# A change to a kernel

A Trainium2 kernel in raw Bass. Each change is traced through the code before it is run; then its result is given, and at the end why.

## The inputs

The reference program's inputs, by name, type and shape:

~~~text
L0_attn_X: float32 [4, 512, 256]
L0_attn_ln_g: float32 [256]
L0_attn_ln_b: float32 [256]
L0_attn_Wq: float32 [256, 256]
L0_attn_bq: float32 [256]
L0_attn_Wk: float32 [256, 256]
L0_attn_bk: float32 [256]
L0_attn_Wv: float32 [256, 256]
L0_attn_bv: float32 [256]
L0_attn_Wo: float32 [256, 256]
L0_attn_bo: float32 [256]
L0_ffn_Wg: float32 [16, 256]
L0_ffn_W1: float32 [16, 176, 256]
L0_ffn_W2: float32 [16, 256, 176]
L0_ffn_W3: float32 [16, 176, 256]
L0_ffn_W1s: float32 [352, 256]
L0_ffn_W2s: float32 [256, 352]
L0_ffn_W3s: float32 [352, 256]
L0_c: float32 [4, 256]
L0_wmod: float32 [256, 1536]
L1_attn_W_in: float32 [1024, 256]
L1_attn_conv_w: float32 [512, 1, 4]
L1_attn_conv_b: float32 [512]
L1_attn_W_out: float32 [256, 512]
L1_attn_W_mlp1: float32 [1024, 256]
L1_attn_W_mlp2: float32 [256, 1024]
L1_ffn_gate_w: float32 [2, 256]
L1_ffn_w_gate: float32 [2, 1024, 256]
L1_ffn_w_up: float32 [2, 1024, 256]
L1_ffn_w_down: float32 [2, 256, 1024]
L1_c: float32 [4, 256]
L1_wmod: float32 [256, 1536]
~~~

## The kernel

This version passes the check below. Parts that the changes do not touch are left out, as marked.

~~~python
# ... lines 1 to 3 stand in the diff
F32 = mybir.dt.float32
F32R = mybir.dt.float32r
I32 = mybir.dt.int32
BF16 = mybir.dt.bfloat16
ALU = mybir.AluOpType
ACT = mybir.ActivationFunctionType
AX_X = mybir.AxisListType.X
P = 128
D = 256
DM = D // P
B, T = 4, 512
NT = B * T // P
TT = T // P
HEADS, DH = 16, 16
QUADS = HEADS // 4
# ... lines 19 to 22 left out
REGION, ROW = B * T + P, D + 2
# ... lines 24 to 31 left out
MLP_T = 4 * D // P
MASKED = -3.0e38
SA, CA, GA, SB, CB, GB = range(6)
def f32(ap):
    return ap.bitcast(F32)
# ... lines 37 to 40 left out
def wait(eng, sem, n):
    if not isinstance(n, int) or n > 0:
        eng.wait_ge(sem, n)
def wavefront(*stages):
    for step in range(B + max(lag for lag, _ in stages)):
        for lag, stage in stages:
            if 0 <= step - lag < B:
                stage(step - lag)
class Chain:
    def __init__(self, eng, sem, start=0):
        self.eng, self.sem, self.n = eng, sem, start
    def link(self, ins):
        ins.then_inc(self.sem, 1)
        self.n = self.n + 1
        return self.n
    def wait(self, n=None):
        self.eng.wait_ge(self.sem, self.n if n is None else n)
class Core:
    def __init__(self, nc, ctx):
        self.nc, self.ctx, self.sems = nc, ctx, []
        sb, dram = self.sb, self.dram
# ... lines 62 to 68 left out
        self.mod_rows = dram("mod_rows", [len(ROW_SETS), B, 2 * D])
        self.later, self.onesb = sb("later", [P, P], BF16), sb("onesb", [P, P], BF16)
        self.rows_out = [self.lasting_sem(f"rows_out{i}") for i in range(len(ROW_SETS))]
# ... lines 72 to 74 left out
    def sb(self, name, shape, dt, ctx=None, side="left"):
        return (ctx or self.ctx).enter_context(self.nc.sbuf_tensor(name, shape, dt, side=side))
    def dram(self, name, shape):
        return self.nc.dram_tensor(name, shape, F32, kind="Internal").ap()
    def sem(self, name):
        sem = self.nc.alloc_semaphore(name=name)
        self.sems.append(sem)
        return sem
    def lasting_sem(self, name):
        return self.nc.alloc_semaphore(name=name)
# ... lines 85 to 88 left out
ROW_SETS = ((0, SA, CA), (0, SB, CB), (0, CB, GB), (1, SA, CA), (1, GA, SB), (1, CB, GB))
def row_set(k, i, parts=slice(0, 2)):
    return k.mod_rows[i, :, parts.start * D:parts.stop * D].partition_broadcast(P)
def row_stats(own, dve, src, stats, mv):
    for t in range(TT):
        own.link(dve.bn_stats(stats[:, t, :], src(t)))
    own.wait()
# ... lines 96 to 101 stand in the diff
    with ExitStack() as c:
# ... lines 103 to 131 stand in the diff
        row_done, rows_in = S("row_done"), [S(f"rows_in{b}") for b in range(B)]
        par_in, w_in, w_hi, w_lo, own_dve, bq_done = S("par_in"), S("w_in"), S("w_hi"), S("w_lo"), S("dve"), S("bq_done")
# ... lines 134 to 137 left out
        q_ready, q_done, qlo_done = S("q_ready"), S("q_done"), S("qlo_done")
        v_ready, vf_done, vhi_done, vlo_done = S("v_ready"), S("vf_done"), S("vhi_done"), S("vlo_done")
        q_out, v_out = heads.q_out, heads.v_out
# ... lines 141 to 149 stand in the diff
                tiles = slice(b * TT, (b + 1) * TT)
                sp.dma_start(k.X[:, tiles], x.rearrange("(t p) d -> p t d", p=P)[:, tiles]).then_inc(x_in[b], 16)
            sp.dma_start(wm[:, 1], wmod[1].rearrange("(m p) n -> p m n", p=P)).then_inc(wm_in[1], 16)
            sp.wait_ge(row_done, 1)
            sp.dma_start(k.mod_rows[0], row[:, 0, :]).then_inc(k.rows_out[0], 16)
            sp.dma_start(gb[:], ln_gb).then_inc(par_in, 16)
            sp.dma_start(bq[:], bqk).then_inc(par_in, 16)
            sp.wait_ge(k.rows_out[0], 16)
            for b in range(B):
                sp.dma_start(rows0[:, b:b + 1, :], k.mod_rows[0, b:b + 1, :].partition_broadcast(P)).then_inc(rows_in[b], 16)
# ... lines 160 to 162 left out
            sp.dma_start(bv[:], bv_row.partition_broadcast(P)).then_inc(par_in, 16)
            def store(b):
                for j in range(4):
# ... lines 166 to 185 stand in the diff
            own.link(pool.memset(k.maskb[:], 0.0))
            own.link(pool.memset(k.later[:], -1.0))
# ... lines 188 to 198 left out
            def root(i):
                def stage(b):
                    pool.wait_ge(var_ready[i], b + 1)
                    pool.tensor_tensor(rs[:, i, b], var[:, i, b], k.mhalf[:, 0:TT], ALU.pow).then_inc(root_done[i], 1)
                return stage
# ... lines 204 to 229 stand in the diff
                if b < 2:
                    for i in (FIRST_LAYER[1:], SECOND_LAYER)[b]:
                        act.wait_ge(row_ready, i + 1)
                        act.activation(row[:, i, :], k.PS[0:B, 2 + i, :], ACT.Copy).then_inc(evicted, 1)
                    act.wait_ge(cols_ready, b + 1)
                    first, last = COL_PARTS[b][0], COL_PARTS[b][-1]
                    act.activation(k.modc[:, b, first:last + 1].rearrange("p c m b -> p (c m b)"),
                                   cols[:, b, DM * first:DM * (last + 1)].rearrange("p j b -> p (j b)"), ACT.Copy).then_inc(evicted, 1)
            def weights(b):
                if b == 0:
                    act.wait_ge(w_in, 48)
                    act.activation(whi[:], wst[:], ACT.Copy).then_inc(w_hi, 1)
# ... lines 242 to 252 left out
            first_norm = normalize(0, lambda b, t: k.X[:, b * TT + t, :], lambda b, t: xh[:, b % 2, t, :],
                                   lambda b: wait(act, xh_used, b - 1), xh_done)
            second_norm = normalize(1, lambda b, t: h[:, b % 2, t, :], lambda b, t: hn[:, t, :],
                                    lambda b: wait(act, hT_ready, b * DM), hn_ready)
            def columns(b):
                if b >= 2:
                    act.wait_ge(v_ready, (b - 1) * 2)
                for m in range(DM):
                    act.wait_ge(hf_done, b * DM + m + 1)
                    act.activation(hhi[:, b % 2, m, :], k.PS[:, m, :], ACT.Identity, scale=gb[:, 0, m:m + 1],
                                   bias=gb[:, 1, m:m + 1]).then_inc(hhi_done, 1)
# ... lines 264 to 292 stand in the diff
                own.link(dve.scalar_tensor_tensor(out=a, in0=v, scalar=-1.0, in1=v, op0=ALU.mult, op1=ALU.max))
# ... lines 294 to 298 left out
            def finish_columns(l):
                if CB in COL_PARTS[l]:
                    own.link(dve.tensor_scalar(k.modc[:, l, CB], k.modc[:, l, CB], 1.0, None, ALU.add))
                for part in (GA, GB):
                    if part in COL_PARTS[l]:
                        gate(k.modc[:, l, part], sgn[:, 0:DM * B].rearrange("p (m b) -> p m b", m=DM),
                             mag[:, 0:DM * B].rearrange("p (m b) -> p m b", m=DM))
            def finish_rows(i):
                for n, part in enumerate(ROW_SETS[i][1:]):
                    half = row[:, i, n * D:(n + 1) * D]
                    if part in (CA, CB):
# ... lines 310 to 313 left out
                dve.sem_inc(row_done, 1)
# ... lines 315 to 332 left out
            dve.sem_inc(row_done, 1)
# ... lines 334 to 348 left out
            def times_row(b):
# ... lines 350 to 353 left out
                dve.tensor_tensor(h[:, b % 2], xh[:, b % 2], row0(b, CA), ALU.mult).then_inc(xh_used, 1)
# ... lines 355 to 358 left out
            def columns(b):
                if b == 0:
                    dve.wait_ge(par_in, 48)
                for m in range(DM):
                    dve.wait_ge(hT_ready, b * DM + m + 1)
                    wait(dve, hlo_done, (b - 1) * DM + m + 1)
                    dve.tensor_scalar(hf[:, m, :], k.PS[:, m, :], gb[:, 0, m:m + 1], gb[:, 1, m:m + 1], ALU.mult, ALU.add).then_inc(hf_done, 1)
            def split_weights(b):
                if b == 0:
                    dve.wait_ge(w_hi, 1)
                    dve.tensor_tensor(wlo[:], wst[:], f32(whi[:]), ALU.subtract).then_inc(w_lo, 1)
            def lo(b):
                if b >= 2:
                    dve.wait_ge(v_ready, (b - 1) * 2)
                for m in range(DM):
                    dve.wait_ge(hhi_done, b * DM + m + 1)
                    dve.wait_ge(hf_done, b * DM + m + 1)
                    dve.tensor_tensor(hlo[:, b % 2, m, :], hf[:, m, :], f32(hhi[:, b % 2, m, :]), ALU.subtract).then_inc(hlo_done, 1)
            def values(b):
# ... lines 378 to 380 left out
                for g in range(2):
                    dve.wait_ge(v_ready, b * 2 + g + 1)
                    dve.tensor_tensor(vf[:, 2 * g:2 * g + 2, :], k.PS[:, 6 + g, :].rearrange("p (t d) -> p t d", t=2),
# ... lines 384 to 391 stand in the diff
                for i, (layer, first, _) in enumerate(ROW_SETS):
                    if layer == l:
                        for m in range(DM):
                            last = pe.matmul(k.PS[0:B, 2 + i, :], scT[:, l, m, :], wm[:, l, m, first * D:(first + 2) * D],
                                             start=(m == 0), stop=(m == DM - 1))
                        last.then_inc(row_ready, 1)
                for part in COL_PARTS[l]:
                    for j in (DM * part, DM * part + 1):
                        for m in range(DM):
                            last = pe.matmul(cols[:, l, j, :], wm[:, l, m, j * P:(j + 1) * P], scT[:, l, m, :],
                                             start=(m == 0), stop=(m == DM - 1))
                last.then_inc(cols_ready, 1)
            def columns(b):
                if b == 0:
                    pe.wait_ge(own_pool, 9)
                    pe.wait_ge(evicted, len(ROW_SETS) + 1)
                    pe.wait_ge(row_done, 1)
# ... lines 409 to 415 left out
            def queries(j):
                def stage(b):
                    if j == 0 and b == 0:
                        pe.wait_ge(w_lo, 1)
                    if j == 0:
                        pe.wait_ge(hlo_done, (b + 1) * DM)
                    if b:
                        pe.wait_ge(q_done, ((b - 1) * 4 + j + 1) * 2)
                    i, m = j // 2, j % 2
                    for d in range(DM):
                        last = split3(pe, k.PS[:, 2 + j, :], whi[:, i, d, m * P:(m + 1) * P], wlo[:, i, d, m * P:(m + 1) * P],
                                      hhi[:, b % 2, d, :], hlo[:, b % 2, d, :], d == 0, d == DM - 1)
                    last.then_inc(q_ready, 1)
                return stage
            def values(b):
                if b:
                    pe.wait_ge(vf_done, b * 2)
                for g in range(2):
                    for t in (2 * g, 2 * g + 1):
                        out = k.PS[:, 6 + g, (t % 2) * D:(t % 2 + 1) * D]
                        for d in range(DM):
                            last = split3(pe, out, hhi[:, b % 2, d, t * P:(t + 1) * P], hlo[:, b % 2, d, t * P:(t + 1) * P],
# ... lines 438 to 443 stand in the diff
    def __init__(self, k, c):
        self.k = k
        self.Q4 = [k.sb(f"Q4_{u}", [P, 2, T], F32R, c, "right") for u in range(2)]
        self.K4 = [k.sb(f"K4_{u}", [P, 4, T], F32R, c, "right") for u in range(2)]
        self.V4 = [k.sb(f"V4_{u}", [P, TT, 4, P], F32R, c, "right") for u in range(2)]
        self.zeroed = k.sem("zeroed")
        self.k_in, self.q_in, self.v_in = ([k.sem(f"{n}_in{u}") for u in range(2)] for n in "kqv")
        self.q_out, self.v_out = [k.sem(f"q_out{j}") for j in range(4)], k.sem("v_out")
    def wait_stored(self, eng, b):
        for j in range(4):
            eng.wait_ge(self.q_out[j], (b + 1) * 32)
        eng.wait_ge(self.v_out, (b + 1) * 16)
    def zero(self, pool):
# ... lines 457 to 464 stand in the diff
                sp.dma_start(f32(self.K4[u][r + 32 * dup:r + 32 * dup + 32, s, :]), src).then_inc(self.k_in[u], 16)
            src = self.k.q_parts[b, q, s]
            sp.dma_start(f32(self.Q4[u][r:r + 32, s // 2, :]), src.rearrange("a r t -> (a r) t")).then_inc(self.q_in[u], 16)
            for dup in range(2):
                sp.dma_start(f32(self.Q4[u][r + 32 + 16 * dup:r + 48 + 16 * dup, s // 2, :]), src[1 - dup]).then_inc(self.q_in[u], 16)
    def load_values(self, sp, b, q, u):
        for s in range(4):
            sp.dma_start(f32(self.V4[u][:, :, s, 32 * s:32 * s + 32]),
                         self.k.v_parts[b].rearrange("t p h d -> p t h d")[:, :, q * 4 + s, :]).then_inc(self.v_in[u], 16)
class OutputWeights:
    def __init__(self, k, c):
        self.st, self.w_in = k.sb("wo_st", [P, QUADS, D], F32, c), k.sem("wo_in")
    def load(self, sp, wo):
        for dup in range(2):
# ... lines 479 to 489 stand in the diff
        nmax = k.sb("nmax", [P, 4, TT], F32, c)
# ... lines 491 to 493 left out
        S = lambda n: k.sem("a2_" + n)
# ... lines 495 to 497 left out
        block = c.enter_context(nc.Block())
        INV, TRANS, LO, VALUES = 1, 2, 3, 4
# ... lines 500 to 508 stand in the diff
                    heads.load_keys(sp, b, qp * 2 + u, u)
                for u in range(2):
                    sp.wait_ge(av_done, it * 8 - 4 + 4 * u)
                    heads.load_values(sp, b, qp * 2 + u, u)
            pair(1, 0, 1)
            heads.wait_stored(sp, B - 1)
            out_weights.load(sp, wo)
            with sp.Fori(1, B) as b:
                pair(b * 2, b, 0)
# ... lines 518 to 523 stand in the diff
                    pool.tensor_tensor(carry[:, e:e + 1], rinv[:, e % 4, 0:1], rinv[:, e % 4, 0:1], ALU.mult)
                    for i in range(TT):
                        w = P * (i + 1)
                        pool.tensor_scalar(PR[:, e % 4, i, 0:w], PR[:, e % 4, i, 0:w], rinv[:, e % 4, i:i + 1], 1.0,
                                           ALU.mult, ALU.mult).then_inc(norm_done, 1)
        def loop(eng, body):
            body(0, lambda e, lag: e >= lag)
            with eng.Fori(1, ITERS) as it:
# ... lines 532 to 534 left out
        def _(pe):
            def body(it, on):
                for e in range(8):
# ... lines 538 to 559 left out
                    def values():
# ... lines 561 to 567 left out
                        for j in (0, 1, 3, 2):
                            w = T - P * j
                            for part, pt in enumerate((PThi, PTlo)):
                                ins = pe.matmul(O[:, P * j:T], V4[u][:, j, s, :], pt[:, ge % 2, PT_AT[j]:PT_AT[j] + w],
                                                start=(s == 0 and j == 0 and part == 0), stop=(s == 3 and j == 2 and part == 1))
# ... lines 573 to 576 left out
                    if on(e, VALUES):
                        values()
                    if on(e, 0):
                        scores(TT - 1)
# ... lines 581 to 586 stand in the diff
            def body(it, on):
                for e in range(8):
# ... lines 589 to 596 left out
                    def hi(n):
# ... lines 598 to 602 left out
                        act.activation(PThi[:, e % 2, at:at + w], k.PS[:, 4 + n, 0:w], ACT.Copy).then_inc(hi_done, 1)
# ... lines 604 to 606 left out
                    if on(e, VALUES) and (e - VALUES) % 4 == 3:
                        q = it * 2 + (0 if e == 7 else -1)
                        act.wait_ge(av_done, (q + 1) * 4)
                        if isinstance(q, int) and q == 0:
                            heads.wait_stored(act, B - 1)
                        act.activation(OT[0][:, q, :], O, ACT.Copy).then_inc(o_hi, 1)
# ... lines 613 to 616 left out
                    if on(e, 0):
                        exponential(TT - 1)
# ... lines 619 to 624 stand in the diff
            def body(it, on):
                for e in range(8):
# ... lines 627 to 630 left out
                    def lo(n):
# ... lines 632 to 636 left out
                        dve.tensor_tensor(PTlo[:, (e - LO) % 2, at:at + w], k.PS[:, 4 + n, 0:w], f32(PThi[:, (e - LO) % 2, at:at + w]),
                                          ALU.subtract).then_inc(lo_done, 1)
# ... lines 639 to 653 left out
                    if on(e, VALUES) and (e - VALUES) % 4 == 3:
                        q = it * 2 + (0 if e == 7 else -1)
                        dve.wait_ge(o_hi, q + 1)
# ... lines 657 to 662 stand in the diff
        self.sorted = k.dram("r_sorted", [L0_EXPERTS * REGION + L0_EXPERTS * P, ROW])
        self.results = k.dram("r_results", [(L0_TOPK * NT + Y_LANES) * P, D])
# ... lines 665 to 669 left out
def attention_output_and_dispatch(k, OT, out_weights, bo_col, d, gate_w, shared_w, weights):
    nc = k.nc
    E, K = L0_EXPERTS, L0_TOPK
# ... lines 673 to 676 left out
    with ExitStack() as c:
        n = lambda s: f"o_{s}"
        sb = lambda name, shape, dt=F32: k.sb(n(name), [P] + shape, dt, c)
        wst = out_weights.st
        whi, wlo = sb("whi", [QUADS, D], F32R), sb("wlo", [QUADS, D], F32R)
# ... lines 682 to 703 left out
        sg, hf = sb("sg", [2, T]), sb("hf", [2, T])
        sst = sg[:].rearrange("p i t -> p (i t)")[:, 0:WS]
        hhi, hlo = sb("hhi", [2, T], F32R), sb("hlo", [2, T], F32R)
        S = lambda s: k.sem(n(s))
# ... lines 708 to 715 left out
        slots_done, w_done, row_done = S("slots_done"), S("w_done"), S("row_done")
# ... lines 717 to 719 left out
        block = c.enter_context(nc.Block())
        SMALL = k.PS[:, 3, :]
        logits, before, total = SMALL[:, 0:TT * 2 * E], SMALL[:, 128:128 + E * TT], SMALL[:, 192:192 + E]
# ... lines 723 to 747 left out
        def _(sp):
            sp.dma_start(bo[:], bo_col).then_inc(b_in, 16)
            sp.dma_start(gst[:], gate_w).then_inc(g_in, 16)
            sp.dma_start(rows_sb[:], row_set(k, 1, slice(0, 1))).then_inc(rows_in, 16)
            sp.dma_start(rows_cb[:], row_set(k, 1, slice(1, 2))).then_inc(rows_in, 16)
            for f in range(F):
                if f:
                    sp.wait_ge(s_lo, f)
                sp.dma_start(sst, shared_w[f]).then_inc(s_in, 16)
            for e in range(W_LANES):
                weights.load(sp, e)
            sp.wait_ge(fill_set, 2)
            sp.dma_start(d.sorted[E * REGION:].rearrange("(n p) e -> p n e", p=P),
                         fill[:].unsqueeze(1).to_broadcast([P, E, ROW])).then_inc(d.filled, 16)
            sp.wait_ge(rows_done, 1)
            for e in range(E):
                row = sp.value_load(fill_row[0:1, e:e + 1], min_val=0, max_val=E * REGION)
                sp.dma_start(d.sorted[bass.ds(row, P), :], fill[:]).then_inc(d.filled, 16)
            sp.wait_ge(d.filled, 16 * (E + 1))
        @block.gpsimd
        def _(pool):
# ... lines 769 to 785 left out
            def root(b):
                if b < B:
                    pool.wait_ge(var_ready, b + 1)
                    pool.tensor_tensor(rs[:, b % 2], var[:, b % 2], k.mhalf[:, 0:TT], ALU.pow).then_inc(root_done, 1)
            def scatter(b, t):
                pool.wait_ge(row_done, (b * TT + t + 1) * 2)
# ... lines 792 to 806 left out
        def _(act):
            act.wait_ge(out_weights.w_in, 8 * 16)
            act.activation(whi[:], wst[:], ACT.Copy).then_inc(w_split, 1)
            act.wait_ge(b_done, 1)
            act.wait_ge(g_in, 16)
            act.activation(g2[:, :, 0, :], gst[:], ACT.Copy).then_inc(g_hi, 1)
            def shared_weights(b):
                if b < F:
                    act.wait_ge(s_in, 16 * (b + 1))
                    act.activation(shi[:, b, :], sst, ACT.Copy).then_inc(s_hi, 1)
# ... lines 817 to 823 left out
            def columns(b):
                for m in range(DM):
                    act.wait_ge(hT_ready, b * DM + m + 1)
                    act.activation(columns_of(0, b, m), k.PS[:, 6 + m, :], ACT.Copy).then_inc(hhi_done, 1)
# ... lines 828 to 830 left out
            def make_rows(t):
                def stage(b):
# ... lines 833 to 837 left out
                    act.activation(hrow[:, t, :, 0:D], h[:, b % 2, t, :].unsqueeze(1).to_broadcast([P, K, D]), ACT.Copy).then_inc(row_done, 1)
                    act.activation(hrow[:, t, :, D:ROW], tail[:, at], ACT.Copy).then_inc(row_done, 1)
# ... lines 840 to 844 left out
            def high(i):
                act.wait_ge(f_done, i + 1)
                wait(act, down_done, i - 1)
                act.activation(hhi[:, i % 2, :], hf[:, i % 2, :], ACT.Copy).then_inc(fhi_done, 1)
            def shared_result(b):
# ... lines 850 to 854 left out
                for m in range(DM):
                    act.activation(yf[:, b % 2, m, :], k.PS[:, 4 + m, :], ACT.Copy, scale=k.modc[:, 0, GB, m, b:b + 1]).then_inc(yf_done, 1)
# ... lines 857 to 866 left out
        def _(dve):
# ... lines 868 to 1004 left out
        def _(pe):
# ... lines 1006 to 1093 left out
def routed_experts(k, d, weights):
    nc = k.nc
    N, E = L0_BLOCKS, L0_EXPERTS
    UP = 2 * L0_FF
    WR = RoutedWeights.WIDTH
    with ExitStack() as c:
        sb = lambda name, shape, dt=F32: k.sb("r_" + name, [P] + shape, dt, c)
        whi, wlo = sb("whi", [E, WR], F32R), sb("wlo", [E, WR], F32R)
# ... lines 1102 to 1104 left out
        hhi, hlo = sb("hhi", [2, 2 * P], F32R), sb("hlo", [2, 2 * P], F32R)
        y, to, spare = sb("y", [Y_LANES, D]), sb("to", [TO_LANES], I32), sb("spare", [Y_LANES])
        S = lambda s: k.sem("r_" + s)
# ... lines 1108 to 1111 left out
        y_ready, y_done, to_done, zeroed = S("y_ready"), S("y_done"), S("to_done"), S("zeroed")
        block = c.enter_context(nc.Block(no_gpsimd_drain=True))
# ... lines 1114 to 1121 left out
        def _(sp):
            def load_weights(e):
                if e < E:
                    sp.wait_ge(w_done, e - W_LANES + 1)
                    weights.load(sp, e)
            def load_block(i):
                if i >= X_LANES:
                    sp.wait_ge(to_done, i - X_LANES + 1)
                    sp.wait_ge(y_done, i - X_LANES + 1)
                row = sp.value_load(d.start[0:1, i:i + 1], min_val=0, max_val=E * REGION + (E - 1) * P)
                sp.dma_start(xg[:, i % X_LANES, :], d.sorted[bass.ds(row, P), :]).then_inc(x_in[i % X_LANES], 16)
            sp.wait_ge(d.table_done, 2)
            AHEAD = 4
            for i in range(AHEAD):
                load_block(i)
            for i in range(N):
                load_weights(i + W_LANES)
                if i + AHEAD < N:
                    load_block(i + AHEAD)
        @block.gpsimd
        def _(pool):
            pool.iota(spare[:], pattern=[[P, Y_LANES]], base=L0_TOPK * B * T, channel_multiplier=1,
                      allow_small_or_imprecise_dtypes=True).then_inc(zeroed, 1)
            pool.memset(h[:, :, L0_FF:], 0.0).then_inc(zeroed, 1)
            pool.wait_ge(zeroed, 2)
            for i in range(N):
                pool.wait_ge(to_done, i + 1)
                pool.wait_ge(y_done, i + 1)
                pool.indirect_dma_start(out=d.results, out_offset=bass.IndirectOffsetOnAxis(ap=to[:, i % TO_LANES:i % TO_LANES + 1], axis=0),
                                        in_=y[:, i % Y_LANES, :], in_offset=None).then_inc(d.y_out[i % Y_LANES], 16)
            for i in range(Y_LANES):
                pool.wait_ge(d.y_out[i], 16 * ((N + Y_LANES - 1 - i) // Y_LANES))
        @block.scalar
        def _(act):
# ... lines 1156 to 1178 left out
        def _(dve):
# ... lines 1180 to 1203 left out
        def _(pe):
# ... lines 1205 to 1241 left out
class MlpWeights:
# ... lines 1243 to 1247 left out
    def load(self, sp):
        half = MLP_T // 2
        for i in range(2):
            part = slice(i * half, (i + 1) * half)
# ... lines 1252 to 1257 left out
        self.wo = self.yf[:].rearrange("p m t -> p (m t)").rearrange("p (e d) -> p e d", e=IT)
# ... lines 1259 to 1268 left out
def gated_conv(k, d, H, hT, weights, mlp_w):
    nc = k.nc
    with ExitStack() as c:
# ... lines 1272 to 1281 left out
        hn = k.sb(n("hn"), [P, 2, TT, D], F32, c)
# ... lines 1283 to 1287 left out
        S = lambda s: k.sem(n(s))
# ... lines 1289 to 1299 left out
        block = c.enter_context(nc.Block())
# ... lines 1301 to 1309 left out
        def _(sp):
            def load_routed(b):
                for i in range(L0_TOPK):
                    rows = d.results[i * B * T + b * T:i * B * T + (b + 1) * T, :]
                    sp.dma_start(yg[b % 2][:, i], rows.rearrange("(t p) d -> p t d", p=P)).then_inc(routed_in[b % 2], 16)
            load_routed(0)
            sp.dma_start(weights.gb[:], row_set(k, 2, slice(1, 2))).then_inc(gb_in, 16)
            weights.load_in(sp)
            load_routed(1)
            weights.load_out(sp)
            for b in range(2, B):
                sp.wait_ge(combined, b - 1)
                load_routed(b)
            sp.wait_ge(combined, B - 1)
            mlp_w.load(sp)
        @block.gpsimd
        def _(pool):
# ... lines 1327 to 1330 left out
            def root(kind):
                def stage(b):
                    pool.wait_ge(var_ready[kind], b + 1)
                    pool.tensor_tensor(rs[:, kind, b], var[:, kind, b], k.mhalf[:, 0:TT], ALU.pow).then_inc(root_done[kind], 1)
                    if b == 0 and kind == IN:
                        pool.wait_ge(w_hi, 2)
                        pool.tensor_tensor(wo_lo[:], wo_st[:], f32(wo_hi[:]), ALU.subtract).then_inc(wo_split, 1)
                return stage
# ... lines 1339 to 1356 left out
        def _(act):
# ... lines 1358 to 1438 left out
        def _(dve):
# ... lines 1440 to 1460 left out
            def modulate(b):
# ... lines 1462 to 1465 left out
                row = lambda part: weights.rows[:, b, part * D:(part + 1) * D].unsqueeze(1).to_broadcast([P, TT, D])
# ... lines 1467 to 1508 left out
        def _(pe):
# ... lines 1510 to 1560 left out
        sb = lambda name, shape, dt=F32: k.sb("d_" + name, [P] + shape, dt, c)
# ... lines 1562 to 1575 left out
def mlp_and_dispatch(k, H, hT, weights, gate_w, d, up_w, up_d):
    nc = k.nc
    WM = DM * P
    E = L1_EXPERTS
    PARTS = E * L1_CHUNKS
    W = up_w.W
    with ExitStack() as c:
        n = lambda s: f"m_{s}"
        wst = weights.st
        whi = k.sb(n("whi"), [P, MLP_T, WM + D], F32R, c)
        wlo = k.sb(n("wlo"), [P, MLP_T, WM + D], F32R, c)
# ... lines 1587 to 1594 left out
        zero = h[:, 1, TT - 1, :]
# ... lines 1596 to 1598 left out
        S = lambda s: k.sem(n(s))
# ... lines 1600 to 1605 left out
        g_in, g_hi, g_lo, zero_set, zeroed, filled = (
# ... lines 1607 to 1610 left out
        block = c.enter_context(nc.Block())
        logits = k.PS[:, 6, 0:TT * 2 * E]
        before = k.PS[:, 7, 0:TT]
# ... lines 1614 to 1636 left out
        def _(sp):
            def load_rows(b):
                if b >= 2:
                    sp.wait_ge(h_done, (b - 1) * TT)
                for i, (rows_of, part) in enumerate(((4, 0), (4, 1), (5, 0))):
                    src = k.mod_rows[rows_of, b:b + 1, part * D:(part + 1) * D].partition_broadcast(P)
                    sp.dma_start(rows[b % 2][:, i:i + 1, :], src).then_inc(rows_in[b % 2], 16)
            load_rows(0)
            sp.dma_start(gst[:], gate_w).then_inc(g_in, 16)
            sp.wait_ge(wlo_done, 4)
            load_rows(1)
            sp.wait_ge(zero_set, 1)
            sp.dma_start(d.sorted.rearrange("(n p) e -> p n e", p=P),
                         zero.unsqueeze(1).to_broadcast([P, L1_BLOCKS, D])).then_inc(zeroed, 16)
            sp.wait_ge(wlo_done, MLP_T)
            for i in range(PARTS):
                if i == 6:
                    load_rows(2)
                if i >= 2:
                    sp.wait_ge(up_w.done, i - 1)
                sp.dma_start(ust[:, i % 2, :], up_d[i // L1_CHUNKS, :, (i % L1_CHUNKS) * W:(i % L1_CHUNKS + 1) * W]).then_inc(u_in[i % 2], 16)
            load_rows(3)
        @block.gpsimd
        def _(pool):
            pool.memset(zero, 0.0).then_inc(zero_set, 1)
            pool.memset(d.zeros[:], 0.0).then_inc(filled, 1)
            pool.iota(d.token[:], pattern=[[P, NT]], base=0, channel_multiplier=1,
                      allow_small_or_imprecise_dtypes=True).then_inc(filled, 1)
            pool.iota(d.back[:], pattern=[[-P, NT]], base=L1_BLOCKS * P - 1, channel_multiplier=-1,
                      allow_small_or_imprecise_dtypes=True).then_inc(filled, 1)
            pool.iota(d.first[:], pattern=[[P, L1_BLOCKS]], base=0, channel_multiplier=0,
                      allow_small_or_imprecise_dtypes=True).then_inc(filled, 1)
            def root(b):
                pool.wait_ge(var_ready, b + 1)
                pool.tensor_tensor(rs[:], var[:], k.mhalf[:, 0:TT], ALU.pow).then_inc(root_done, 1)
            def scatter(b):
                if b == 0:
                    pool.wait_ge(zeroed, 16)
                pool.wait_ge(slots_done, b + 1)
                for t in range(TT):
                    pool.indirect_dma_start(out=d.sorted, out_offset=bass.IndirectOffsetOnAxis(ap=d.slots[:, b * TT + t:b * TT + t + 1], axis=0),
                                            in_=h[:, b % 2, t, :], in_offset=None).then_inc(d.scattered[b], 16)
            wavefront((0, root), (0, scatter))
        @block.scalar
        def _(act):
# ... lines 1682 to 1703 left out
            def up_hi(j):
                src, hi_out, _ = up_tiles(j)
# ... lines 1706 to 1713 left out
        def _(dve):
# ... lines 1715 to 1802 left out
        def _(pe):
# ... lines 1804 to 1859 left out
def sorted_experts(k, d, up_w, down_d, out):
# ... lines 1861 to 1864 left out
    with ExitStack() as c:
        sb = lambda name, shape, dt=F32: k.sb("x_" + name, [P] + shape, dt, c)
# ... lines 1867 to 1870 left out
        hhi, hlo = sb("hhi", [3, 2 * P], F32R), sb("hlo", [3, 2 * P], F32R)
# ... lines 1872 to 1875 left out
        S = lambda s: k.sem("x_" + s)
# ... lines 1877 to 1882 left out
        block = c.enter_context(nc.Block())
# ... lines 1884 to 1890 left out
        def _(sp):
# ... lines 1892 to 1919 left out
        def _(pool):
            for i in range(2):
                pool.wait_ge(y_out[i], 16 * ((N + 1 - i) // 2))
            for b in range(B):
                for t in range(b * TT, (b + 1) * TT):
                    pool.indirect_dma_start(out=yg[:, t, :], out_offset=None, in_=results,
                                            in_offset=bass.IndirectOffsetOnAxis(ap=d.slots[:, t:t + 1], axis=0)).then_inc(y_back[b], 16)
        @block.scalar
        def _(act):
            def down_weights(s):
                if s < C:
                    act.wait_ge(w2_in[s], 16 * L1_EXPERTS)
                    act.activation(w2[:, :, 2 * s:2 * s + 2, 0, :], w2st[:, s], ACT.Copy).then_inc(w2_hi, 1)
            def block_hi(s):
                if s % C == 0:
# ... lines 1935 to 1938 left out
                    act.activation(xhi[:, i % 2, :], k.PS[:, XT, 0:D], ACT.Copy).then_inc(xhi_done, 1)
# ... lines 1940 to 1943 left out
            def split_h(s):
                act.wait_ge(hT_ready, s + 1)
                wait(act, y_ready, s - 2)
                act.activation(hhi[:, s % 3, :], k.PS[:, HT[s % 2], 0:2 * P], ACT.Copy).then_inc(hhi_done, 1)
            def result(s):
                if s % C == C - 1:
# ... lines 1950 to 1952 left out
                    act.activation(yr[:, i % 2, :], k.PS[:, Y[i % 2], D:2 * D], ACT.Copy).then_inc(yr_done, 1)
            steps((-2, block_hi), (0, silu), (0, down_weights), (1, split_h), (3, result))
        @block.vector
        def _(dve):
            def down_weights(s):
                if s < C:
                    dve.wait_ge(w2_hi, s + 1)
                    f = slice(2 * s, 2 * s + 2)
                    dve.tensor_tensor(w2[:, :, f, 1, :], w2st[:, s], f32(w2[:, :, f, 0, :]), ALU.subtract).then_inc(w2_done, 1)
            def block_lo(s):
                if s % C == 0:
                    i = s // C
                    dve.wait_ge(xhi_done, i + 1)
                    dve.tensor_tensor(xlo[:, i % 2, :], k.PS[:, XT, 0:D], f32(xhi[:, i % 2, :]), ALU.subtract).then_inc(xlo_done, 1)
# ... lines 1967 to 1970 left out
            def split_h(s):
                dve.wait_ge(hhi_done, s + 1)
                dve.tensor_tensor(hlo[:, s % 3, :], k.PS[:, HT[s % 2], 0:2 * P], f32(hhi[:, s % 3, :]), ALU.subtract).then_inc(hlo_done, 1)
# ... lines 1974 to 1992 left out
        def _(pe):
# ... lines 1994 to 2091 left out
def program(nc, a, out):
    with ExitStack() as ctx:
        k = Core(nc, ctx)
        dispatch0 = Dispatch0(k, ctx)
        routed = ctx.enter_context(ExitStack())
# ... lines 2097 to 2106 stand in the diff
        routed_experts(k, dispatch0, weights)
        routed.close()
# ... lines 2109 to 2120 left out
def kernel(**inputs):
    import numpy as np
    import concourse.bacc as bacc
    from concourse.bass_utils import run_bass_kernel_spmd
# ... lines 2125 to 2131 left out
~~~

## The check

Each version is built for the chip and then run in the instruction-level simulator with its race detector on. The run must end, and the outputs must be finite and agree with the reference within bounds. A version can fail by a data race, a semaphore race, a deadlock, NaN or inf, wrong values, a read of memory that it has not written, or a refusal by the build. The simulator fills memory that was never written with NaN and refuses most reads of bytes that still belong to an earlier tile. The race detector takes semaphore waits and drains, with what follows from them, as order. Queue order serves between TensorE's matmuls and transposes, except in the row-tile case below; on another engine it does not order a compute instruction's write after an earlier compute instruction's read, whatever the distance. It also counts as data races, when nothing orders them, two engines on one PSUM bank and 32-partition quadrant, reads included; two matmuls from different row tiles of one tiling mode into one bank and quadrant; and two Pool instructions in which different Q7 cores both read or both write the same 16 partitions, the cores being counted from each operand's start partition. A wait on an engine's compute instruction covers its earlier compute instructions. Most reads of SBUF or PSUM bytes last written under another tensor's name are refused, padding included.

## Change 1, to the kernel above

~~~diff
--- before.py
+++ after.py
@@ -1,3 +1,4 @@
+from collections import namedtuple
 from contextlib import ExitStack
 import concourse.bass as bass
 from concourse import mybir
@@ -96,6 +97,7 @@
     for t in range(TT):
         own.link(dve.bn_aggr(mv[:, t, :], stats[:, t, :]))
     own.wait()
+InputPrograms = namedtuple("InputPrograms", "sync gpsimd scalar vector tensor")
 def attention_inputs(k, heads, x, cT, wmod, w, ln_gb, bqk, bv_row):
     nc = k.nc
     COL_PARTS = ((GA, SB, CB, GB), (GA,))
@@ -103,29 +105,33 @@
         qhi = k.sb("qhi", [P, 4, T], F32R, c)
         qlo = k.sb("qlo", [P, 4, T], F32R, c)
         vp = k.sb("vp", [P, TT, HEADS, 2, DH], F32R, c)
-        cs = k.sb("cs", [P, 2, DM, B], F32, c)
-        scT = k.sb("scT", [P, 2, DM, B], F32, c)
         wm = k.sb("wm", [P, 2, DM, 6 * D], F32, c)
+        whi = k.sb("whi", [P, 3, DM, D], F32R, c)
+        wlo = k.sb("wlo", [P, 3, DM, D], F32R, c)
+        hhi = k.sb("hhi", [P, 2, DM, T], F32R, c)
+        hlo = k.sb("hlo", [P, 2, DM, T], F32R, c)
+        qf = k.sb("qf", [P, 4, T], F32, c)
+        vf = k.sb("vf", [P, TT, D], F32, c)
+        odd = wm[:].rearrange("p l m n -> p (l m n)").bitcast(F32R).rearrange("p (i n) -> p i n", i=3)
+        qhi = qhi[:], odd[:, 0].rearrange("p (j t) -> p j t", j=4)
+        qlo = qlo[:], odd[:, 1].rearrange("p (j t) -> p j t", j=4)
+        vp = vp[:], odd[:, 2].rearrange("p (t h a d) -> p t h a d", t=TT, h=HEADS, a=2)
         row = k.sb("row", [B, len(ROW_SETS), 2 * D], F32, c)
         sgn = k.sb("sgn", [P, D], F32, c)
         mag = k.sb("mag", [P, D], F32, c)
         rows0 = k.sb("rows0", [P, B, 2 * D], F32, c)
+        xh, h = k.sb("xh", [P, 2, TT, D], F32, c), k.sb("h", [P, 2, TT, D], F32, c)
+        hn = k.sb("hn", [P, TT, D], F32, c)
         wst = k.sb("wst", [P, 3, DM, D], F32, c)
-        whi = k.sb("whi", [P, 3, DM, D], F32R, c)
-        wlo = k.sb("wlo", [P, 3, DM, D], F32R, c)
+        hf = k.sb("hf", [P, DM, T], F32, c)
+        cs = k.sb("cs", [P, 2, DM, B], F32, c)
+        scT = k.sb("scT", [P, 2, DM, B], F32, c)
         gb = k.sb("gb", [P, 2, DM], F32, c)
         bq = k.sb("bq", [P, 2, DM], F32, c)
         bv = k.sb("bv", [P, D], F32, c)
         stats = k.sb("stats", [P, 2, TT, 6], F32, c)
         mv = k.sb("mv", [P, 2, B, TT, 2], F32, c)
         var, rs, nb = (k.sb(n, [P, 2, B, TT], F32, c) for n in ("var", "rs", "nb"))
-        xh, h = k.sb("xh", [P, 2, TT, D], F32, c), k.sb("h", [P, 2, TT, D], F32, c)
-        hn = k.sb("hn", [P, TT, D], F32, c)
-        hf = k.sb("hf", [P, DM, T], F32, c)
-        hhi = k.sb("hhi", [P, 2, DM, T], F32R, c)
-        hlo = k.sb("hlo", [P, 2, DM, T], F32R, c)
-        qf = k.sb("qf", [P, 4, T], F32, c)
-        vf = k.sb("vf", [P, TT, D], F32, c)
         S = lambda n: k.sem("a1_" + n)
         c_in, x_in, wm_in = S("c_in"), [S(f"x_in{b}") for b in range(B)], [S(f"wm_in{l}") for l in range(2)]
         silu_done, row_ready, cols_ready, evicted = S("silu_done"), S("row_ready"), S("cols_ready"), S("evicted")
@@ -141,9 +147,7 @@
         cols = k.PS[:, 0:2, 0:12 * B].rearrange("p l (j b) -> p l j b", j=12)
         FIRST_LAYER = [i for i, r in enumerate(ROW_SETS) if r[0] == 0]
         SECOND_LAYER = [i for i, r in enumerate(ROW_SETS) if r[0] == 1]
-        block = c.enter_context(nc.Block())
-        @block.sync
-        def _(sp):
+        def sync(sp):
             sp.dma_start(cs[:], cT).then_inc(c_in, 16)
             sp.dma_start(wm[:, 0], wmod[0].rearrange("(m p) n -> p m n", p=P)).then_inc(wm_in[0], 16)
             for b in range(B):
@@ -166,20 +170,24 @@
                     sp.wait_ge(q_done, (b * 4 + j + 1) * 2)
                     sp.wait_ge(qlo_done, b * 4 + j + 1)
                     dst = (k.q_parts, k.k_parts)[j // 2]
-                    for part, tile in enumerate((qhi, qlo)):
+                    for part, tile in enumerate((qhi[b % 2], qlo[b % 2])):
                         sp.dma_start(dst[b, 2 * (j % 2):2 * (j % 2) + 2, :, part].rearrange("q s r t -> (q s) r t"),
                                      f32(tile[:, j, :])).then_inc(q_out[j], 16)
                 sp.wait_ge(vhi_done, (b + 1) * 2)
                 sp.wait_ge(vlo_done, (b + 1) * 2)
                 sp.dma_start(k.v_parts[b].rearrange("t p h d -> p t (h d)"),
-                             f32(vp[:].rearrange("p t h a d -> p t (h a d)"))).then_inc(v_out, 16)
+                             f32(vp[b % 2].rearrange("p t h a d -> p t (h a d)"))).then_inc(v_out, 16)
+            store(0)
+            store(1)
             sp.wait_ge(heads.zeroed, 4)
-            for b in range(B):
-                store(b)
-            for i in range(1, len(ROW_SETS)):
-                sp.wait_ge(k.rows_out[i], 16)
-        @block.gpsimd
-        def _(pool):
+            heads.wait_stored(sp, 0)
+            heads.load_keys(sp, 0, 0, 0)
+            for u in range(2):
+                heads.load_values(sp, 0, u, u)
+            store(2)
+            heads.load_keys(sp, 0, 1, 1)
+            store(3)
+        def gpsimd(pool):
             own = Chain(pool, own_pool)
             own.link(pool.memset(k.mhalf[:], -0.5))
             own.link(pool.memset(k.ident[:], 0.0))
@@ -204,26 +212,26 @@
             def zero(b):
                 if b == 0:
                     heads.zero(pool)
+            def store_rows(b):
+                for i in ((1,), (2,), (3, 4), (5,))[b]:
+                    pool.wait_ge(row_done, i + 1)
+                    pool.dma_start(k.mod_rows[i], row[:, i, :]).then_inc(k.rows_out[i], 16)
             def queries(j):
                 def stage(b):
-                    if b:
-                        pool.wait_ge(q_out[j], b * 32)
+                    if b >= 2:
+                        pool.wait_ge(q_out[j], (b - 1) * 32)
                     pool.wait_ge(q_done, (b * 4 + j + 1) * 2)
-                    pool.tensor_tensor(qlo[:, j, :], qf[:, j, :], f32(qhi[:, j, :]), ALU.subtract).then_inc(qlo_done, 1)
+                    pool.tensor_tensor(qlo[b % 2][:, j, :], qf[:, j, :], f32(qhi[b % 2][:, j, :]), ALU.subtract).then_inc(qlo_done, 1)
                 return stage
             def values_lo(b):
                 for g in range(2):
                     pool.wait_ge(vhi_done, b * 2 + g + 1)
                     for t in (2 * g, 2 * g + 1):
-                        last = pool.tensor_tensor(vp[:, t, :, 1, :], vf[:, t, :].rearrange("p (h d) -> p h d", d=DH),
-                                                 f32(vp[:, t, :, 0, :]), ALU.subtract)
+                        last = pool.tensor_tensor(vp[b % 2][:, t, :, 1, :], vf[:, t, :].rearrange("p (h d) -> p h d", d=DH),
+                                                 f32(vp[b % 2][:, t, :, 0, :]), ALU.subtract)
                     last.then_inc(vlo_done, 1)
-            wavefront((8, values_lo), (0, root(0)), (4, zero), (5, root(1)), (7, queries(0)), (7, queries(1)), (7, queries(2)), (7, queries(3)))
-            for i in range(1, len(ROW_SETS)):
-                pool.wait_ge(row_done, i + 1)
-                pool.dma_start(k.mod_rows[i], row[:, i, :]).then_inc(k.rows_out[i], 16)
-        @block.scalar
-        def _(act):
+            wavefront((8, values_lo), (0, root(0)), (4, zero), (5, root(1)), (7, queries(0)), (7, queries(1)), (7, queries(2)), (7, queries(3)), (6, store_rows))
+        def scalar(act):
             act.wait_ge(c_in, 16)
             act.activation(scT[:], cs[:], ACT.Silu).then_inc(silu_done, 1)
             def evict(b):
@@ -264,29 +272,27 @@
             def queries(j):
                 def stage(b):
                     act.wait_ge(q_ready, b * 4 + j + 1)
+                    if b >= 2:
+                        act.wait_ge(q_out[j], (b - 1) * 32)
                     if b:
-                        act.wait_ge(q_out[j], b * 32)
-                    for out in (qf[:, j, :], qhi[:, j, :]):
+                        act.wait_ge(qlo_done, (b - 1) * 4 + j + 1)
+                    for out in (qf[:, j, :], qhi[b % 2][:, j, :]):
                         act.activation(out, k.PS[:, 2 + j, :], ACT.Identity, scale=(0.25 if j < 2 else 1.0),
                                        bias=bq[:, j // 2, j % 2:j % 2 + 1]).then_inc(q_done, 1)
                 return stage
             def values(b):
-                if b:
-                    act.wait_ge(v_out, b * 16)
+                if b >= 2:
+                    act.wait_ge(v_out, (b - 1) * 16)
                 for g in range(2):
                     act.wait_ge(vf_done, b * 2 + g + 1)
                     for t in (2 * g, 2 * g + 1):
-                        last = act.activation(vp[:, t, :, 0, :], vf[:, t, :].rearrange("p (h d) -> p h d", d=DH), ACT.Copy)
+                        last = act.activation(vp[b % 2][:, t, :, 0, :], vf[:, t, :].rearrange("p (h d) -> p h d", d=DH), ACT.Copy)
                     last.then_inc(vhi_done, 1)
-            def first_keys(b):
-                if b >= 2:
-                    act.wait_ge(heads.zeroed, 4)
-                    heads.wait_stored(act, 0)
-                    heads.load_keys(act, 0, 0, 0, range(2 * b - 4, 2 * b - 2))
             wavefront((2, columns), (3, queries(0)), (3, queries(1)), (3, queries(2)), (0, first_norm), (0, evict), (1, weights), (1, second_norm),
-                      (3, queries(3)), (3, values), (3, first_keys))
-        @block.vector
-        def _(dve):
+                      (3, queries(3)), (3, values))
+            for i in range(1, len(ROW_SETS)):
+                act.wait_ge(k.rows_out[i], 16)
+        def vector(dve):
             own = Chain(dve, own_dve)
             def gate(v, s, a):
                 own.link(dve.tensor_scalar(s, v, 0.0, 2.0, ALU.is_ge, ALU.mult))
@@ -384,8 +390,7 @@
                                       bv[:].unsqueeze(1).to_broadcast([P, 2, D]), ALU.add).then_inc(vf_done, 1)
             wavefront((3, times_row), (0, first_stats), (3, plus_row), (1, shift(0)), (3, second_stats), (3, split_weights), (4, columns), (3, shift(1)),
                       (4, lo), (4, modulations), (5, values))
-        @block.tensor
-        def _(pe):
+        def tensor(pe):
             pe.wait_ge(silu_done, 1)
             for l in range(2):
                 pe.wait_ge(wm_in[l], 16)
@@ -438,6 +443,9 @@
                                           whi[:, 2, d, :], wlo[:, 2, d, :], d == 0, d == DM - 1)
                     last.then_inc(v_ready, 1)
             wavefront((2, values), (2, queries(2)), (2, queries(3)), (1, queries(0)), (1, queries(1)), (0, columns))
+            pe.wait_ge(q_done, B * 4 * 2)
+            pe.wait_ge(vf_done, B * 2)
+        return InputPrograms(sync, gpsimd, scalar, vector, tensor)
 PT_AT = (0, 4 * P, 8 * P, 7 * P)
 PT_BANKS = ((0, 4 * P), (4 * P, 4 * P), (8 * P, 2 * P))
 class Heads:
@@ -457,8 +465,8 @@
         for u in range(2):
             pool.memset(f32(self.K4[u][:]), 0.0).then_inc(self.zeroed, 1)
             pool.memset(f32(self.V4[u][:]), 0.0).then_inc(self.zeroed, 1)
-    def load_keys(self, sp, b, q, u, heads=range(4)):
-        for s in heads:
+    def load_keys(self, sp, b, q, u):
+        for s in range(4):
             r = 64 * (s % 2)
             src = self.k.k_parts[b, q, s].rearrange("a r t -> (a r) t")
             for dup in range(2):
@@ -479,11 +487,12 @@
             for h in range(4):
                 sp.dma_start(self.st[32 * h + 16 * dup:32 * h + 16 * dup + 16],
                              wo.rearrange("(q h r) n -> h r q n", q=QUADS, h=4)[h]).then_inc(self.w_in, 16)
-def attention(k, heads, OT, out_weights, wo):
+def attention(k, inputs, heads, OT, out_weights, wo):
     nc = k.nc
     NQ = B * QUADS
     with ExitStack() as c:
         Q4, K4, V4, k_in, q_in, v_in = heads.Q4, heads.K4, heads.V4, heads.k_in, heads.q_in, heads.v_in
+        k.sb("stored_last", [P, 5184], F32, c)
         PR = k.sb("PR", [P, 4, TT, T], F32, c)
         PThi = k.sb("PThi", [P, 2, 10 * P], F32R, c)
         PTlo = k.sb("PTlo", [P, 2, 10 * P], F32R, c)
@@ -500,9 +509,7 @@
         ITERS = NQ // 2
         @block.sync
         def _(sp):
-            heads.load_keys(sp, 0, 1, 1)
-            for u in range(2):
-                heads.load_values(sp, 0, u, u)
+            inputs.sync(sp)
             def pair(it, b, qp):
                 for u in range(2):
                     sp.wait_ge(s_ready, it * 32 - 16 + 16 * u)
@@ -518,6 +525,7 @@
                 pair(b * 2 + 1, b, 1)
         @block.gpsimd
         def _(pool):
+            inputs.gpsimd(pool)
             with pool.Fori(0, ITERS) as it:
                 for e in range(8):
                     pool.wait_ge(inv_done, it * 8 + e + 1)
@@ -581,6 +589,7 @@
                     if on(e, TRANS):
                         for bank in range(3):
                             transposes(bank)
+            inputs.tensor(pe)
             loop(pe, body)
         @block.scalar
         def _(act):
@@ -619,6 +628,7 @@
                     if on(e, TRANS):
                         hi(1)
                         hi(2)
+            inputs.scalar(act)
             loop(act, body)
         @block.vector
         def _(dve):
@@ -657,6 +667,7 @@
                         dve.tensor_tensor(OT[1][:, q, :], O, f32(OT[0][:, q, :]), ALU.subtract).then_inc(o_lo, 1)
                     if on(e, 0):
                         maximum(3)
+            inputs.vector(dve)
             loop(dve, body)
 class Dispatch0:
     def __init__(self, k, c):
@@ -2097,10 +2108,10 @@
         with ExitStack() as c:
             with ExitStack() as att:
                 heads = Heads(k, att)
-                attention_inputs(k, heads, a["x"], a["cT"], (a["wmod0"], a["wmod1"]), a["wqkv"], a["ln_gb"], a["bqk"], a["bv"])
+                inputs = attention_inputs(k, heads, a["x"], a["cT"], (a["wmod0"], a["wmod1"]), a["wqkv"], a["ln_gb"], a["bqk"], a["bv"])
                 OT = [k.sb(f"OT{i}", [P, B * QUADS, T], F32R, c) for i in range(2)]
                 out_weights = OutputWeights(k, c)
-                attention(k, heads, OT, out_weights, a["wo"])
+                attention(k, inputs, heads, OT, out_weights, a["wo"])
             weights = RoutedWeights(k, routed, a["routed0"])
             attention_output_and_dispatch(k, OT, out_weights, a["bo"], dispatch0, a["gate0"], a["shared0"], weights)
         k.recycle()
~~~

### Trace

1. Hunks in diff order.
 - Imports and `InputPrograms`: names only.
 - Allocation hunk: `attention_inputs` buffers are reordered; `qhi`, `qlo`, `vp` become pairs, the odd one a view `odd` of `wm`.
 - Block hunk: `nc.Block()` and its decorators go; the five functions become `sync`, `gpsimd`, `scalar`, `vector`, `tensor`.
 - `sync` hunk: `store(b)` uses set `b % 2`; `store(0)`, `store(1)`, then `zeroed`, `wait_stored(sp, 0)`, first keys and values, `store(2)`, more keys, `store(3)`; the `rows_out` waits leave.
 - `gpsimd` hunk: `store_rows` joins the wavefront at lag 6; the `q_out` wait becomes `(b - 1) * 32` for `b >= 2`.
 - `scalar` hunk: the same change of `q_out` and `v_out` waits, a new `qlo_done` wait, `first_keys` gone, `rows_out` waits at the end.
 - `tensor` hunk: final waits on `q_done` 32 and `vf_done` 8.
 - `load_keys`, `attention` and `program`: a pad `stored_last`, and the input programs run at the head of the attention block.

2. Layout, in bytes per partition from the common base. Inputs: `qhi` 0, `qlo` 8192, `vp` 16384, `wm` 24576, `whi` 49152, `wlo` 55296, `hhi` 61440, `hlo` 69632, `qf` 77824, `vf` 86016, `row` 90112, `sgn` 102400, `mag` 103424, `rows0` 104448, `xh` 112640, `h` 120832, `hn` 129024, `wst` 133120, `hf` 139264, `cs` 143360. Attention: `OT` 0 to 65536, `wo_st` to 69632, `stored_last` (20736) to 90368, `PR` to 123136, `PThi` to 133376, `PTlo` to 143616, then `nmax` over `bv`. The two sets of tensors share bytes, with no block boundary between them now.

3. Are the odd views legal? `wm` has 2*2*1536 = 6144 elements, so `i=3` gives 2048 each: 4*512 for `qhi`, and 4*16*2*16 for `vp`. The name remains `wm`, so no foreign name is read. Its matmul readers end before PE's first `queries`, and ACT writes `odd` at b = 1 only behind `act.wait_ge(q_ready, b * 4 + j + 1)`. This closes.

4. Does `PR` overwrite live input? `row` is the source of Pool's DMAs; ACT ends its part with `act.wait_ge(k.rows_out[i], 16)`, one DMA per semaphore. Row 0's store is awaited by `sp.wait_ge(k.rows_out[0], 16)`, which leads to `rows_in`. `rows0`, `xh`, `h` are used by DVE and ACT. PE's scores come after `pe.wait_ge(vf_done, B * 2)`, which is DVE's last input instruction and covers its earlier ones. ACT and DVE act on scores only after PE signals. `PThi`, `PTlo` and `nmax` stand behind the same chain.

5. Can `OT` or `wo_st` overwrite an unsent store? `act.activation(OT[0][:, q, :], O, ACT.Copy)` at q = 0 is preceded by `heads.wait_stored(act, B - 1)`: in the prologue e = 7 is the first with `on(e, 4)` and remainder 3, and q = 0 there is an int. `out_weights.load` follows `heads.wait_stored(sp, B - 1)`. The counts are totals, 4*32 and 4*16, so all stores must have landed. This closes.

6. PSUM: the last input readers are ACT on banks 2 to 5 (`q_done` 32) and DVE on 6 and 7 (`vf_done` 8). Banks 0 and 1 go through `hhi_done` and `hf_done` to `hlo_done`, which PE's `queries(0)` awaits. PE therefore reaches attention with every bank released.

7. Can the new waits deadlock? ACT `queries` at b = 1 needs `qlo_done` 1 to 4, from Pool at step 7, behind `store_rows(0)` with `row_done` 2. DVE's modulations are at lag 4, and its step 6 needs ACT's `columns(2)`, which stands ahead of `queries(0)` in ACT's step 4. `store_rows(3)` at step 9 needs 6. How many rows each modulation stage finishes is in lines left out. No cycle is seen.

8. Data reuse by set: `qf` at b = 1 is rewritten after `act.wait_ge(qlo_done, (b - 1) * 4 + j + 1)`, so Pool has read it. `vf` at b = 1 is written by DVE; the guards at the head of `values` are in lines 378 to 380, left out.

9. Now the counts of `q_out[j]`. Each `store(b)` issues two DMAs, `.then_inc(q_out[j], 16)` for the hi and lo parts, so 32 per b. In the old code, `act.wait_ge(q_out[j], b * 32)` stood before the writes that release `store(b)`; at b = 1 it required 32, so `store(1)` could not be issued until both DMAs of `store(0)` had landed. One generation was in flight at a time, and every wait equalled all increments issued so far.

10. In the new code ACT's b = 1 has no `q_out` wait (`if b >= 2`), nor has Pool's. `store(1)` needs `q_done` (4 + j + 1)*2 and `qlo_done` 4 + j + 1. Does any link behind these pass through `q_out`? ACT at b = 1 waits on `q_ready` (PE) and `qlo_done` 1 to 4 (Pool's subtraction at b = 0); PE waits on `q_done`; Pool waits on `q_done` and `row_done`. None involves a landed store. So SP may issue `store(1)` for j while both DMAs of `store(0)` for j are in flight: four DMAs, worth 64, on `q_out[j]`.

11. What waits for 32 then? ACT and Pool at b = 2: `act.wait_ge(q_out[j], (b - 1) * 32)`. SP itself: `store(0)`, `store(1)`, `sp.wait_ge(heads.zeroed, 4)`, then `heads.wait_stored(sp, 0)`, that is `q_out[j]` >= 32 and `v_out` >= 16, after issuing 64 and 32. The value can be made up partly of `store(1)`'s increments.

12. Does SP's queue order settle which increments come first? The Trainium skill's DMA page says completion is not FIFO per issuing engine, and that two in-flight DMAs sharing one semaphore can satisfy a wait for the first before it has fully landed. So the suspicion does not close.

13. Could an earlier wait cover it? SP waits on nothing but `q_done`, `qlo_done`, `vhi_done`, `vlo_done` and `zeroed` in between. For `v_out`, ACT's `values(1)` also has no wait now, and `store(1)` needs only `vhi_done` 4 and `vlo_done` 4. The same overlap exists at b = 3, with a wait for 64 while `store(2)` may be in flight.

14. Consequence: the even `qhi`, `qlo` and `vp` could be rewritten while being sent, and `load_keys(sp, 0, 0, 0)` could read `k_parts[0]` before it lands. Both follow from the ambiguous wait. The wait itself is the first thing to be met, and the check names it: a wait that different increments can meet.

15. Weighing: the overlay, PSUM and views close on printed lines, and no cycle appears. The unsplit `q_out[j]` and `v_out` carry two generations of stores with waits for the first alone. The forecast is a semaphore race, with a data race on the rewritten buffers or loaded parts as the second reading.

Verdict before the run: it fails with a semaphore race (chance of passing: 17 in 100).

### Result

The version failed with a semaphore race.

~~~text
SemaphoreRace: Pool (I-660) waits for semaphore $122 q_out0 >= 32, which can be met by SP (I-74) (incremented it to 16), SP (I-75) (incremented it to 32) and also by SP (I-93) (incremented it to 48), SP (I-94) (incremented it to 64): on hardware the wait may pass after either.
~~~

## Trying a fix

Steps 10 and 11 found it: I-74 and I-75 are `store(0)`'s two DMAs on `q_out0`, I-93 and I-94 `store(1)`'s, and Pool's I-660 waits for 32 at b = 2. Each `q_out[j]` and `v_out` needs one semaphore per buffer set, with counts per set.

~~~diff
--- before.py
+++ after.py
@@ -173,9 +173,9 @@
                     for part, tile in enumerate((qhi[b % 2], qlo[b % 2])):
                         sp.dma_start(dst[b, 2 * (j % 2):2 * (j % 2) + 2, :, part].rearrange("q s r t -> (q s) r t"),
-                                     f32(tile[:, j, :])).then_inc(q_out[j], 16)
+                                     f32(tile[:, j, :])).then_inc(q_out[j][b % 2], 16)
                 sp.wait_ge(vhi_done, (b + 1) * 2)
                 sp.wait_ge(vlo_done, (b + 1) * 2)
                 sp.dma_start(k.v_parts[b].rearrange("t p h d -> p t (h d)"),
-                             f32(vp[b % 2].rearrange("p t h a d -> p t (h a d)"))).then_inc(v_out, 16)
+                             f32(vp[b % 2].rearrange("p t h a d -> p t (h a d)"))).then_inc(v_out[b % 2], 16)
             store(0)
             store(1)
@@ -220,5 +220,5 @@
                 def stage(b):
                     if b >= 2:
-                        pool.wait_ge(q_out[j], (b - 1) * 32)
+                        pool.wait_ge(q_out[j][b % 2], b // 2 * 32)
                     pool.wait_ge(q_done, (b * 4 + j + 1) * 2)
                     pool.tensor_tensor(qlo[b % 2][:, j, :], qf[:, j, :], f32(qhi[b % 2][:, j, :]), ALU.subtract).then_inc(qlo_done, 1)
@@ -274,5 +274,5 @@
                     act.wait_ge(q_ready, b * 4 + j + 1)
                     if b >= 2:
-                        act.wait_ge(q_out[j], (b - 1) * 32)
+                        act.wait_ge(q_out[j][b % 2], b // 2 * 32)
                     if b:
                         act.wait_ge(qlo_done, (b - 1) * 4 + j + 1)
@@ -283,5 +283,5 @@
             def values(b):
                 if b >= 2:
-                    act.wait_ge(v_out, (b - 1) * 16)
+                    act.wait_ge(v_out[b % 2], b // 2 * 16)
                 for g in range(2):
                     act.wait_ge(vf_done, b * 2 + g + 1)
@@ -457,9 +457,12 @@
         self.zeroed = k.sem("zeroed")
         self.k_in, self.q_in, self.v_in = ([k.sem(f"{n}_in{u}") for u in range(2)] for n in "kqv")
-        self.q_out, self.v_out = [k.sem(f"q_out{j}") for j in range(4)], k.sem("v_out")
+        self.q_out = [[k.sem(f"q_out{j}_{u}") for u in range(2)] for j in range(4)]
+        self.v_out = [k.sem(f"v_out{u}") for u in range(2)]
     def wait_stored(self, eng, b):
-        for j in range(4):
-            eng.wait_ge(self.q_out[j], (b + 1) * 32)
-        eng.wait_ge(self.v_out, (b + 1) * 16)
+        for u in range(2):
+            stores = (b + 2 - u) // 2
+            for j in range(4):
+                wait(eng, self.q_out[j][u], stores * 32)
+            wait(eng, self.v_out[u], stores * 16)
     def zero(self, pool):
         for u in range(2):
~~~

At b = 2 and 3 each wait counts exactly the earlier store of its own set, and the next store on that semaphore needs work issued after the wait. `wait_stored` asks for one store of set 0 at b = 0 and for two of each set at `B - 1`. Five more semaphores are taken. A left-out line that uses `v_out`, or a data race hidden in the shared bytes, is the remaining risk; the printed chains argue against both. Chance of passing: 80 in 100.

The patched version passed the check.

The run confirms that one semaphore per buffer set and q index, and one per set for `v_out`, removes the ambiguous waits. The patched version was not run on a chip. The patch cures the fault: the second store of a set follows waits that only that set's first store can meet. Stores 0 and 1 may still overlap, so nothing of the change is given up; five more semaphores are the price. The `q_out` and `v_out` hunks were not tested apart.

## Why change 1 failed

The rule is that a wait must not be met by increments of a later DMA that is ordered neither after the wait nor after the counted ones; the message states the ambiguity. Before the change, `act.wait_ge(q_out[j], b * 32)` at b = 1 stood ahead of the `q_done` that releases `store(1)`, so the stores of one batch only were in flight on a `q_out[j]`.

A chip is at risk too (not run): the Trainium skill's DMA page says two in-flight DMAs sharing a semaphore can meet a wait before the first has fully landed. Pool could then overwrite `qlo[0]` while it is being sent.

The trace in hindsight. The forecast was right, by the reported cause. Steps 10 to 12 decided it. Step 9's "every wait equalled all increments issued so far" holds for the `b * 32` waits of ACT and Pool, but it is false for `heads.wait_stored(act, 0)` in the old `first_keys`, which asked for 32 at b = 2 and b = 3. That was harmless, because ACT had already waited for 64 on each `q_out[j]` by then. Step 5's totals, 128 and 64, are right, and its inference holds because nothing further increments them. Step 7 rested on left-out modulation lines and step 8 on left-out guards in `values`. The patched version, which leaves the order of work and the overlay alone, settles step 7's deadlock doubt and supports the overlay steps in the simulator only. The rewritten-buffer hazard of step 14 is gone there.

To carry over. When a buffer is doubled and its reuse wait moves back by one batch, check whether stores of two batches can be in flight on one semaphore; DMA completion is not FIFO per issuing engine. If they can be, and a wait counts the first alone, give each set its own semaphore, or order the later store after the wait or after the increments that it counts.
